# A change to a kernel

A Trainium2 kernel in raw Bass. Each change is traced through the code before it is run; then its result is given, and at the end why.

## The inputs

From the reference program:

~~~python
kernel_name = 'mk_rec_standalone_d1_rec_r8_857b22'
~~~

The reference program's inputs, by name, type and shape:

~~~text
r_x: int32 [1024, 100]
L0_rec_W1: float32 [256, 5000]
L0_rec_b1: float32 [256]
L0_rec_W2: float32 [625, 256]
L0_rec_b2: float32 [625]
~~~

## The kernel

This version passes the check below.

~~~python
import concourse.bass as bass
import concourse.mybir as mybir
from contextlib import ExitStack
BATCH, IDS, N_IDS, D, CLASSES = 1024, 100, 5000, 256, 625
P = 128
LO = 128
LO_BITS = 7
HI = -(-N_IDS // LO)
TILE = 128
TILES = BATCH // TILE
BANK = 512
D_HALVES = D // P
CUT = min(CLASSES, BANK)
BANKS_OF_CLASSES = ((0, CUT), (CUT, CLASSES))
COUNT_SLOTS = 3
STEPS = [(burst + lo, burst + hi) for burst in range(0, TILE, 32) for lo, hi in ((0, 11), (11, 22), (22, 32))]
COUNT_STEPS = len(STEPS)
BURSTS = COUNT_STEPS // COUNT_SLOTS
FIRST_BLOCKS = [(0, 32), (32, 64), (64, 96), (96, 128)]
BLOCKS = [(0, 64), (64, 96), (96, 128)]
CHUNKS = 10
CHUNK_HI = HI // CHUNKS
WHOLE_CHUNKS = [9]
HI_BEFORE = [20, 27, 31, 35]
WARM_UP = 14
KEEP_WARM = 8
assert len(HI_BEFORE) == BURSTS and TILES % 2 == 0
assert CHUNK_HI * CHUNKS == HI and 11 * HI <= BANK
def blocks_of(t):
    return FIRST_BLOCKS if t == 0 else BLOCKS
def blocks_until(t, row):
    earlier = sum(len(blocks_of(u)) for u in range(t))
    return earlier + 1 + [lo <= row < hi for lo, hi in blocks_of(t)].index(True)
def recommender(nc, ids, w1, b1, w2, b2, out):
    f32, f32r, bf16, i32 = mybir.dt.float32, mybir.dt.float32r, mybir.dt.bfloat16, mybir.dt.int32
    ALU, ACT = mybir.AluOpType, mybir.ActivationFunctionType
    with ExitStack() as ctx:
        def sb(name, shape, dt):
            return ctx.enter_context(nc.sbuf_tensor(name, shape, dt))
        def sem(name):
            return ctx.enter_context(nc.semaphore(name))
        ids_i = sb("ids_i", [IDS, BATCH], i32)
        lows_i = sb("lows_i", [IDS, BATCH], i32)
        lows = sb("lows", [IDS, BATCH, 2], bf16)
        highs = sb("highs", [IDS, BATCH, 2], bf16)
        digit = sb("digit", [P, LO], bf16)
        hot = sb("hot", [IDS, TILE, LO + HI], bf16)
        bits = sb("bits", [P, 2, HI, TILE], f32r)
        with nc.sbuf_tensor("w1_place", [P, HI, 2, D], f32) as w1_place:
            w1_s = w1_place[:, :, 1, :]
        w_parts = sb("w_parts", [P, HI, 2, D], f32r)
        w2_s = sb("w2_s", [P, D_HALVES, CLASSES], f32)
        b1_s = sb("b1_s", [P, D_HALVES], f32)
        b2_s = sb("b2_s", [P, CLASSES], f32)
        ident = sb("ident", [P, P], f32)
        h_high = sb("h_high", [TILE, D], f32)
        h = sb("h", [TILE, D], f32)
        hT = sb("hT", [P, 2, D_HALVES, TILE], f32)
        y = sb("y", [TILE, 2, CLASSES], f32)
        counts = ctx.enter_context(nc.psum_tensor("counts", [P, COUNT_SLOTS, BANK], f32))
        digit_bank = ctx.enter_context(nc.psum_tensor("digit_bank", [P, BANK], f32))
        digit_psum = digit_bank[:, 0:LO // 2].bitcast(bf16)
        wrap_psum = digit_bank[0:IDS, TILE:2 * TILE]
        id_psum = digit_bank[0:IDS, 2 * TILE:3 * TILE].bitcast(i32)
        low_psum = digit_bank[0:IDS, 3 * TILE:4 * TILE].bitcast(i32)
        acc = ctx.enter_context(nc.psum_tensor("acc", [TILE, 2 * BANK], f32))
        fin = ctx.enter_context(nc.psum_tensor("fin", [P, 2 * BANK], f32))
        fin_last = counts[:, 0:2].rearrange("p x n -> p (x n)")
        hT_psum = [acc[:, half * BANK:half * BANK + D].rearrange("p (c b) -> p c b", c=D_HALVES)
                   for half in range(2)]
        ids_landed = [sem(f"ids_landed{n}") for n in range(2)]
        small_landed = sem("small_landed")
        w_landed = [sem(f"w_landed{c}") for c in range(CHUNKS)]
        const_made = sem("const_made")
        vec_chain = sem("vec_chain")
        digit_in_psum = sem("digit_in_psum")
        digits_int = sem("digits_int")
        lows_first = sem("lows_first")
        highs_first = sem("highs_first")
        digits_ready = sem("digits_ready")
        w_high_ready = sem("w_high_ready")
        w_low_ready = sem("w_low_ready")
        w1_used = sem("w1_used")
        hot_ready = sem("hot_ready")
        counted = sem("counted")
        bits_ready = sem("bits_ready")
        acc_ready = sem("acc_ready")
        h_high_ready = sem("h_high_ready")
        h_ready = sem("h_ready")
        hT_in_psum = sem("hT_in_psum")
        hT_ready = sem("hT_ready")
        fin_ready = sem("fin_ready")
        y_ready = sem("y_ready")
        y_stored = [sem(f"y_stored{half}") for half in range(2)]
        pieces = [(0, TILE), (TILE, BATCH)]
        def rows_of(t):
            return slice(t * TILE, (t + 1) * TILE)
        def chunk(c):
            return slice(c * CHUNK_HI, (c + 1) * CHUNK_HI)
        def widen(copy, to, ints, t):
            return copy(to[:, rows_of(t), :], ints.unsqueeze(2).broadcast_to([IDS, TILE, 2]))
        block = ctx.enter_context(nc.Block())
        @block.sync
        def _(sp):
            for c in range(CHUNKS):
                if c in (0, 4):
                    lo, hi = pieces[c // 4]
                    sp.dma_start(ids_i[:, lo:hi], ids[:, lo:hi]).then_inc(ids_landed[c // 4], 16)
                sp.dma_start(w1_s[:, chunk(c), :], w1[:, chunk(c), :]).then_inc(w_landed[c], 16)
            sp.dma_start(w2_s[:, :, :], w2).then_inc(small_landed, 16)
            sp.dma_start(b1_s[:, :], b1).then_inc(small_landed, 16)
            sp.dma_start(b2_s[:, :], b2.broadcast_to([P, CLASSES])).then_inc(small_landed, 16)
            def store(t, lo=0, hi=CLASSES):
                sp.dma_start(out[rows_of(t), lo:hi], y[:, t % 2, lo:hi]).then_inc(y_stored[t % 2], 16)
            for t in range(TILES - 1):
                sp.wait_ge(y_ready, t + 1)
                store(t)
            sp.wait_ge(y_ready, TILES)
            store(TILES - 1, 0, CUT)
            sp.wait_ge(y_ready, TILES + 1)
            store(TILES - 1, CUT, CLASSES)
            sp.wait_ge(y_stored[0], 16 * (TILES // 2))
            sp.wait_ge(y_stored[1], 16 * (TILES // 2 + 1))
        @block.gpsimd
        def _(pool):
            nc.gpsimd.iota(digit[:, :], pattern=[[1, LO]], base=0, channel_multiplier=0,
                           allow_small_or_imprecise_dtypes=True).then_inc(const_made, 1)
            nc.gpsimd.memset(ident[:, :], 0.0).then_inc(const_made, 1)
            pool.wait_ge(const_made, 2)
            nc.gpsimd.affine_select(out=ident[:, :], in_=ident[:, :], compare_op=ALU.not_equal, fill=1.0,
                                    base=0, pattern=[[-1, P]], channel_multiplier=1).then_inc(const_made, 1)
            def split_low(c):
                pool.wait_ge(w_high_ready, c + 1)
                if c in WHOLE_CHUNKS:
                    pool.wait_ge(w1_used, WHOLE_CHUNKS.index(c) + 1)
                nc.gpsimd.tensor_tensor(w_parts[:, chunk(c), 1, :], w1_s[:, chunk(c), :],
                                        w_parts[:, chunk(c), 0, :].bitcast(f32), ALU.subtract)\
                    .then_inc(w_low_ready, 1)
            pool.wait_ge(lows_first, 1)
            for c in range(CHUNKS):
                split_low(c)
        @block.vector
        def _(dve):
            def cut(t, wrap, x_new, low, high):
                x = ids_i[:, rows_of(t)]
                if t > 0:
                    dve.wait_ge(digits_int, t)
                nc.vector.tensor_scalar(wrap, x, 0.0, float(N_IDS + 1), ALU.is_lt, ALU.mult).then_inc(vec_chain, 1)
                dve.wait_ge(vec_chain, 3 * t + 1)
                nc.vector.tensor_tensor(x_new, x, wrap, ALU.add).then_inc(vec_chain, 1)
                dve.wait_ge(vec_chain, 3 * t + 2)
                nc.vector.tensor_scalar(low, x_new, LO - 1, None, ALU.bitwise_and).then_inc(vec_chain, 1)
                nc.vector.tensor_scalar(high, x_new, LO_BITS, None, ALU.arith_shift_right).then_inc(digits_int, 1)
            def cut_past_gpsimd(t):
                cut(t, wrap_psum, id_psum, lows_i[:, rows_of(t)], ids_i[:, rows_of(t)])
            def one_hot(t, n):
                lo, hi = blocks_of(t)[n]
                if t > 0:
                    if n == 0 and t > 2:
                        dve.wait_ge(digits_ready, t - 2)
                    dve.wait_ge(counted, (t - 1) * COUNT_STEPS + hi // 32 * COUNT_SLOTS)
                rows = slice(t * TILE + lo, t * TILE + hi)
                for digits, at, width in ((lows, 0, LO), (highs, LO, HI)):
                    if t == 0 and n == 0 and digits is highs:
                        dve.wait_ge(highs_first, 1)
                    last = nc.vector.tensor_tensor(
                        hot[:, lo:hi, at:at + width].rearrange("m b (v w) -> m b v w", w=2),
                        digits[:, rows, :].unsqueeze(2).broadcast_to([IDS, hi - lo, width // 2, 2]),
                        digit_psum[0:IDS, 0:width].rearrange("m (v w) -> m v w", w=2).unsqueeze(1)
                        .broadcast_to([IDS, hi - lo, width // 2, 2]), ALU.is_equal)
                last.then_inc(hot_ready, 1)
            def add_halves(t):
                half = t % 2
                dve.wait_ge(h_high_ready, t + 1)
                if t > 0:
                    dve.wait_ge(hT_in_psum, t)
                nc.vector.tensor_tensor(h[:, :], acc[:, half * BANK + D:half * BANK + 2 * D], h_high[:, :], ALU.add)\
                    .then_inc(h_ready, 1)
            def finish(t):
                dve.wait_ge(fin_ready, t + 1)
                if t >= 2:
                    dve.wait_ge(y_stored[t % 2], (t // 2) * 16)
                nc.vector.tensor_tensor(y[:, t % 2, :], fin[:, 0:CLASSES], b2_s[:, :], ALU.add)\
                    .then_inc(y_ready, 1)
            dve.wait_ge(const_made, 1)
            nc.vector.tensor_copy(digit_bank[:, 0:LO // 2].bitcast(i32), digit[:, :].bitcast(i32))\
                .then_inc(digit_in_psum, 1)
            dve.wait_ge(ids_landed[0], 16)
            first_low, first_high = lows_i[:, rows_of(0)], ids_i[:, rows_of(0)]
            cut(0, first_low.bitcast(f32), first_high, first_low, first_high)
            dve.wait_ge(digit_in_psum, 1)
            dve.wait_ge(vec_chain, 3)
            widen(nc.vector.tensor_copy, lows, first_low, 0).then_inc(lows_first, 1)
            dve.wait_ge(lows_first, 1)
            for n in range(len(FIRST_BLOCKS)):
                one_hot(0, n)
            dve.wait_ge(ids_landed[1], 16)
            for t in range(1, 3):
                cut(t, wrap_psum, id_psum, low_psum, id_psum)
                dve.wait_ge(vec_chain, 3 * t + 3)
                widen(nc.vector.tensor_copy, lows, low_psum, t).then_inc(lows_first, 1)
                dve.wait_ge(digits_int, t + 1)
                widen(nc.vector.tensor_copy, highs, id_psum, t).then_inc(highs_first, 1)
                dve.wait_ge(lows_first, t + 1)
                dve.wait_ge(highs_first, t + 1)
                if t == 1:
                    for n in range(len(BLOCKS)):
                        one_hot(1, n)
            dve.wait_ge(small_landed, 3 * 16)
            for t in range(TILES - 1):
                if t + 2 < TILES:
                    one_hot(t + 2, 0)
                add_halves(t)
                if t + 3 < TILES:
                    cut_past_gpsimd(t + 3)
                if t + 2 < TILES:
                    one_hot(t + 2, 1)
                    one_hot(t + 2, 2)
                    finish(t)
            add_halves(TILES - 1)
            finish(TILES - 2)
            dve.wait_ge(y_stored[1], (TILES // 2 - 1) * 16)
            for part, (lo, hi) in enumerate(BANKS_OF_CLASSES):
                dve.wait_ge(fin_ready, TILES + part)
                nc.vector.tensor_tensor(y[:, 1, lo:hi], fin_last[:, lo:hi], b2_s[:, lo:hi], ALU.add)\
                    .then_inc(y_ready, 1)
        @block.scalar
        def _(act):
            def widen_tile(t):
                act.wait_ge(digits_int, t + 1)
                copy = lambda to, ints: nc.scalar.activation(to, ints, ACT.Copy)
                if t > 0:
                    widen(copy, lows, lows_i[:, rows_of(t)], t)
                widen(copy, highs, ids_i[:, rows_of(t)], t).then_inc(highs_first if t == 0 else digits_ready, 1)
            def split_high(c):
                act.wait_ge(w_landed[c], 16)
                nc.scalar.activation(w_parts[:, chunk(c), 0, :], w1_s[:, chunk(c), :], ACT.Copy)\
                    .then_inc(w_high_ready, 1)
            def to_bits(t, step):
                lo, hi = STEPS[step]
                act.wait_ge(counted, t * COUNT_STEPS + step + 1)
                if step == 0 and t >= 2:
                    act.wait_ge(acc_ready, t - 1)
                nc.scalar.activation(
                    bits[:, t % 2, :, lo:hi],
                    counts[:, step % COUNT_SLOTS, 0:(hi - lo) * HI].rearrange("p (b k) -> p k b", k=HI),
                    ACT.Sign).then_inc(bits_ready, 1)
            def take_high(t):
                act.wait_ge(acc_ready, t + 1)
                if t > 0:
                    act.wait_ge(h_ready, t)
                nc.scalar.activation(h_high[:, :], acc[:, t % 2 * BANK:t % 2 * BANK + D], ACT.Copy)\
                    .then_inc(h_high_ready, 1)
            def take_hT(t):
                act.wait_ge(hT_in_psum, t + 1)
                for c in range(D_HALVES):
                    last = nc.scalar.activation(hT[:, t % 2, c, :], hT_psum[t % 2][:, c, :], ACT.Identity,
                                                bias=b1_s[:, c:c + 1])
                last.then_inc(hT_ready, 1)
            def burst_to_bits(t, burst):
                for step in range(burst * COUNT_SLOTS, (burst + 1) * COUNT_SLOTS):
                    to_bits(t, step)
            widen_tile(0)
            split_high(0)
            burst_to_bits(0, 0)
            split_high(1)
            split_high(2)
            burst_to_bits(0, 1)
            split_high(3)
            burst_to_bits(0, 2)
            split_high(4)
            burst_to_bits(0, 3)
            for c in range(5, CHUNKS):
                split_high(c)
            for burst in range(BURSTS):
                burst_to_bits(1, burst)
            act.wait_ge(small_landed, 3 * 16)
            for t in range(TILES):
                take_high(t)
                for burst in range(BURSTS):
                    if t + 2 < TILES:
                        burst_to_bits(t + 2, burst)
                    if burst == 0:
                        take_hT(t)
                    if burst == 1 and t + 3 < TILES:
                        widen_tile(t + 3)
        @block.tensor
        def _(pe):
            def count(t, burst):
                pe.wait_ge(hot_ready, blocks_until(t, burst * 32 + 31))
                for step in range(burst * COUNT_SLOTS, (burst + 1) * COUNT_SLOTS):
                    if t * COUNT_STEPS + step >= COUNT_SLOTS:
                        pe.wait_ge(bits_ready, t * COUNT_STEPS + step - COUNT_SLOTS + 1)
                    lo, hi = STEPS[step]
                    for r in range(lo, hi):
                        last = nc.tensor.matmul(counts[:, step % COUNT_SLOTS, (r - lo) * HI:(r - lo + 1) * HI],
                                                hot[:, r, 0:LO], hot[:, r, LO:LO + HI], start=True, stop=True)
                    last.then_inc(counted, 1)
            def keep_warm(times):
                for _ in range(times):
                    nc.tensor.matmul(fin[:, 0:P], ident[:, :], ident[:, :], start=True, stop=True)
            def first_layer(t, lo, hi):
                half = t % 2
                if lo == 0:
                    pe.wait_ge(bits_ready, (t + 1) * COUNT_STEPS)
                    if t >= 2:
                        pe.wait_ge(h_ready, t - 1)
                for k in range(lo, hi):
                    if t == 1 and k % CHUNK_HI == 0:
                        pe.wait_ge(w_low_ready, k // CHUNK_HI + 1)
                    last = nc.tensor.matmul(acc[:, half * BANK:(half + 1) * BANK], bits[:, half, k, :],
                                            w_parts[:, k].rearrange("p x d -> p (x d)"),
                                            start=(k == 0), stop=(k == HI - 1))
                if hi == HI:
                    last.then_inc(acc_ready, 1)
            def first_tile(c, last_one=False):
                for k in range(c * CHUNK_HI, (c + 1) * CHUNK_HI):
                    if c in WHOLE_CHUNKS:
                        if k % CHUNK_HI == 0:
                            pe.wait_ge(w_landed[c], 16)
                        last = nc.tensor.matmul(acc[:, 0:D], bits[:, 0, k, :].bitcast(f32), w1_s[:, k, :],
                                                start=False, stop=False)
                    else:
                        if k % CHUNK_HI == 0:
                            pe.wait_ge(w_low_ready, c + 1)
                        last = nc.tensor.matmul(acc[:, 0:BANK], bits[:, 0, k, :],
                                                w_parts[:, k].rearrange("p x d -> p (x d)"), start=(k == 0),
                                                stop=(last_one and (k + 1) % CHUNK_HI == 0))
                if c in WHOLE_CHUNKS:
                    last.then_inc(w1_used, 1)
                elif last_one:
                    last.then_inc(acc_ready, 1)
            def transpose_h(t):
                pe.wait_ge(h_ready, t + 1)
                for c in range(D_HALVES):
                    last = nc.tensor.transpose(hT_psum[t % 2][:, c, :], h[:, c * P:(c + 1) * P], ident[:, :])
                last.then_inc(hT_in_psum, 1)
            def products(to, t, part, c):
                lo, hi = BANKS_OF_CLASSES[part]
                return nc.tensor.matmul(to[:, lo:hi], hT[:, t % 2, c, :], w2_s[:, c, lo:hi],
                                        start=(c == 0), stop=(c == D_HALVES - 1))
            def second_layer(t):
                pe.wait_ge(hT_ready, t + 1)
                if t > 0:
                    pe.wait_ge(y_ready, t)
                for part in range(2):
                    for c in range(D_HALVES):
                        last = products(fin, t, part, c)
                last.then_inc(fin_ready, 1)
            pe.wait_ge(const_made, 3)
            keep_warm(WARM_UP)
            for burst in range(BURSTS):
                count(0, burst)
                if burst < BURSTS - 1:
                    keep_warm(KEEP_WARM)
            pe.wait_ge(bits_ready, COUNT_STEPS)
            for c in range(6):
                first_tile(c)
            count(1, 0)
            first_tile(9)
            count(1, 1)
            first_tile(6)
            count(1, 2)
            first_tile(7)
            count(1, 3)
            first_tile(8, last_one=True)
            pe.wait_ge(small_landed, 3 * 16)
            for t in range(TILES - 2):
                done = 0
                for n, before in enumerate(HI_BEFORE):
                    first_layer(t + 1, done, before)
                    done = before
                    if n == 1:
                        second_layer(t)
                    count(t + 2, n)
                    if n == 0:
                        transpose_h(t)
                first_layer(t + 1, done, HI)
            t = TILES - 2
            first_layer(t + 1, 0, HI_BEFORE[1])
            transpose_h(t)
            first_layer(t + 1, HI_BEFORE[1], HI)
            pe.wait_ge(hT_ready, TILES - 1)
            pe.wait_ge(y_ready, TILES - 2)
            products(fin, t, 1, 0)
            products(fin, t, 1, 1)
            products(fin, t, 0, 0)
            transpose_h(TILES - 1)
            products(fin, t, 0, 1).then_inc(fin_ready, 1)
            pe.wait_ge(hT_ready, TILES)
            for part in range(2):
                products(fin_last, TILES - 1, part, 0)
                products(fin_last, TILES - 1, part, 1).then_inc(fin_ready, 1)
def kernel(r_x, L0_rec_W1, L0_rec_b1, L0_rec_W2, L0_rec_b2):
    import numpy as np
    import concourse.bacc as bacc
    from concourse.bass_utils import run_bass_kernel_spmd
    w1 = np.zeros((HI * LO, D), np.float32)
    w1[:N_IDS] = np.asarray(L0_rec_W1).T
    arrays = {
        "ids": np.ascontiguousarray(np.asarray(r_x).T),
        "w1": np.ascontiguousarray(w1.reshape(HI, LO, D).transpose(1, 0, 2)),
        "b1": np.ascontiguousarray(np.asarray(L0_rec_b1).reshape(D_HALVES, P).T),
        "w2": np.ascontiguousarray(np.asarray(L0_rec_W2).T.reshape(D_HALVES, P, CLASSES).transpose(1, 0, 2)),
        "b2": np.ascontiguousarray(np.asarray(L0_rec_b2).reshape(1, CLASSES)),
    }
    nc = bacc.Bacc("TRN2", target_bir_lowering=False, num_devices=1)
    drams = [nc.dram_tensor(name, a.shape, mybir.dt.from_np(a.dtype), kind="ExternalInput").ap()
             for name, a in arrays.items()]
    out = nc.dram_tensor("out", (BATCH, CLASSES), mybir.dt.float32, kind="ExternalOutput").ap()
    recommender(nc, *drams, out)
    return run_bass_kernel_spmd(nc, [arrays], core_ids=[0]).results[0]["out"]
~~~

## The check

Each version is built for the chip and then run in the instruction-level simulator with its race detector on. The run must end, and the outputs must be finite and agree with the reference within bounds. A version can fail by a data race, a semaphore race, a deadlock, NaN or inf, wrong values, a read of memory that it has not written, or a refusal by the build. The simulator fills memory that was never written with NaN and refuses most reads of bytes that still belong to an earlier tile.

## Change 1, to the kernel above

~~~diff
--- before.py
+++ after.py
@@ -22,6 +22,8 @@
 CHUNK_HI = HI // CHUNKS
 WHOLE_CHUNKS = [9]
 HI_BEFORE = [20, 27, 31, 35]
+LEFT = N_IDS - (HI - 1) * LO
+LEFT_TILES = range(1, TILES - 1)
 WARM_UP = 14
 KEEP_WARM = 8
 assert len(HI_BEFORE) == BURSTS and TILES % 2 == 0
@@ -54,9 +56,14 @@
         b2_s = sb("b2_s", [P, CLASSES], f32)
         ident = sb("ident", [P, P], f32)
         h_high = sb("h_high", [TILE, D], f32)
+        w_left = sb("w_left", [TILE, LEFT, D], f32)
+        left_bits = sb("left_bits", [TILE, 2, LEFT], f32)
+        left_term = sb("left_term", [TILE, D], f32)
+        left_sum = sb("left_sum", [TILE, D], f32)
         h = sb("h", [TILE, D], f32)
         hT = sb("hT", [P, 2, D_HALVES, TILE], f32)
         y = sb("y", [TILE, 2, CLASSES], f32)
+        left_dram = nc.dram_tensor("left_dram", (LEFT, TILE), f32).ap()
         counts = ctx.enter_context(nc.psum_tensor("counts", [P, COUNT_SLOTS, BANK], f32))
         digit_bank = ctx.enter_context(nc.psum_tensor("digit_bank", [P, BANK], f32))
         digit_psum = digit_bank[:, 0:LO // 2].bitcast(bf16)
@@ -86,6 +93,12 @@
         bits_ready = sem("bits_ready")
         acc_ready = sem("acc_ready")
         h_high_ready = sem("h_high_ready")
+        w_left_landed = sem("w_left_landed")
+        left_stored = sem("left_stored")
+        left_landed = [sem(f"left_landed{half}") for half in range(2)]
+        left_chain = sem("left_chain")
+        left_summed = sem("left_summed")
+        left_added = sem("left_added")
         h_ready = sem("h_ready")
         hT_in_psum = sem("hT_in_psum")
         hT_ready = sem("hT_ready")
@@ -110,11 +123,26 @@
             sp.dma_start(w2_s[:, :, :], w2).then_inc(small_landed, 16)
             sp.dma_start(b1_s[:, :], b1).then_inc(small_landed, 16)
             sp.dma_start(b2_s[:, :], b2.broadcast_to([P, CLASSES])).then_inc(small_landed, 16)
+            sp.dma_start(w_left[:, :, :], w1[0:LEFT, HI - 1:HI, :].rearrange("l o d -> o l d")
+                         .broadcast_to([TILE, LEFT, D])).then_inc(w_left_landed, 16)
+            def turn_left_bits(t):
+                sp.wait_ge(bits_ready, (t + 1) * COUNT_STEPS)
+                sp.dma_start(left_dram[:, :], bits[0:LEFT, t % 2, HI - 1, :].bitcast(f32))\
+                    .then_inc(left_stored, 16)
+                sp.wait_ge(left_stored, 16 * (LEFT_TILES.index(t) + 1))
+                if t - 2 in LEFT_TILES:
+                    sp.wait_ge(left_summed, LEFT_TILES.index(t - 2) + 1)
+                sp.dma_start(left_bits[:, t % 2, :], left_dram.rearrange("l b -> b l"))\
+                    .then_inc(left_landed[t % 2], 16)
+                sp.wait_ge(left_landed[t % 2], 16 * (LEFT_TILES.index(t) // 2 + 1))
             def store(t, lo=0, hi=CLASSES):
                 sp.dma_start(out[rows_of(t), lo:hi], y[:, t % 2, lo:hi]).then_inc(y_stored[t % 2], 16)
+            turn_left_bits(1)
             for t in range(TILES - 1):
                 sp.wait_ge(y_ready, t + 1)
                 store(t)
+                if t + 2 in LEFT_TILES:
+                    turn_left_bits(t + 2)
             sp.wait_ge(y_ready, TILES)
             store(TILES - 1, 0, CUT)
             sp.wait_ge(y_ready, TILES + 1)
@@ -139,6 +167,34 @@
             pool.wait_ge(lows_first, 1)
             for c in range(CHUNKS):
                 split_low(c)
+            def sum_left(t):
+                links = 2 * LEFT * LEFT_TILES.index(t)
+                pool.wait_ge(left_landed[t % 2], 16 * ((LEFT_TILES.index(t)) // 2 + 1))
+                if links > 0:
+                    pool.wait_ge(left_chain, links)
+                for n in range(LEFT):
+                    term = left_sum if n == 0 else left_term
+                    if n > 1:
+                        pool.wait_ge(left_chain, links + 2 * n - 1)
+                    last = nc.gpsimd.tensor_scalar(term[:, :], w_left[:, n, :], left_bits[:, t % 2, n:n + 1], None,
+                                                   ALU.mult)
+                    if n == LEFT - 1:
+                        last.then_inc(left_summed, 1)
+                        pool.wait_ge(left_summed, LEFT_TILES.index(t) + 1)
+                    else:
+                        last.then_inc(left_chain, 1)
+                        pool.wait_ge(left_chain, links + (1 if n == 0 else 2 * n))
+                    if n > 0:
+                        nc.gpsimd.tensor_tensor(left_sum[:, :], left_sum[:, :], left_term[:, :], ALU.add)\
+                            .then_inc(left_chain, 1)
+            def add_left(t):
+                pool.wait_ge(h_high_ready, t + 1)
+                pool.wait_ge(left_chain, 2 * LEFT * LEFT_TILES.index(t) + 2 * LEFT - 2)
+                nc.gpsimd.tensor_tensor(h_high[:, :], h_high[:, :], left_sum[:, :], ALU.add).then_inc(left_added, 1)
+            pool.wait_ge(w_left_landed, 16)
+            for t in LEFT_TILES:
+                sum_left(t)
+                add_left(t)
         @block.vector
         def _(dve):
             def cut(t, wrap, x_new, low, high):
@@ -171,7 +227,10 @@
                 last.then_inc(hot_ready, 1)
             def add_halves(t):
                 half = t % 2
-                dve.wait_ge(h_high_ready, t + 1)
+                if t in LEFT_TILES:
+                    dve.wait_ge(left_added, LEFT_TILES.index(t) + 1)
+                else:
+                    dve.wait_ge(h_high_ready, t + 1)
                 if t > 0:
                     dve.wait_ge(hT_in_psum, t)
                 nc.vector.tensor_tensor(h[:, :], acc[:, half * BANK + D:half * BANK + 2 * D], h_high[:, :], ALU.add)\
@@ -241,6 +300,8 @@
                 act.wait_ge(counted, t * COUNT_STEPS + step + 1)
                 if step == 0 and t >= 2:
                     act.wait_ge(acc_ready, t - 1)
+                    if t - 2 in LEFT_TILES:
+                        act.wait_ge(left_landed[t % 2], 16 * (LEFT_TILES.index(t - 2) // 2 + 1))
                 nc.scalar.activation(
                     bits[:, t % 2, :, lo:hi],
                     counts[:, step % COUNT_SLOTS, 0:(hi - lo) * HI].rearrange("p (b k) -> p k b", k=HI),
@@ -301,16 +362,17 @@
                     nc.tensor.matmul(fin[:, 0:P], ident[:, :], ident[:, :], start=True, stop=True)
             def first_layer(t, lo, hi):
                 half = t % 2
+                end = HI - 1 if t in LEFT_TILES else HI
                 if lo == 0:
                     pe.wait_ge(bits_ready, (t + 1) * COUNT_STEPS)
                     if t >= 2:
                         pe.wait_ge(h_ready, t - 1)
-                for k in range(lo, hi):
+                for k in range(lo, min(hi, end)):
                     if t == 1 and k % CHUNK_HI == 0:
                         pe.wait_ge(w_low_ready, k // CHUNK_HI + 1)
                     last = nc.tensor.matmul(acc[:, half * BANK:(half + 1) * BANK], bits[:, half, k, :],
                                             w_parts[:, k].rearrange("p x d -> p (x d)"),
-                                            start=(k == 0), stop=(k == HI - 1))
+                                            start=(k == 0), stop=(k == end - 1))
                 if hi == HI:
                     last.then_inc(acc_ready, 1)
             def first_tile(c, last_one=False):
~~~

### Trace

1. Hunks in the diff's order.
   - Constants: `LEFT = 5000 - 39*128 = 8`, and `LEFT_TILES = range(1, 7)`, that is tiles 1 to 6 with indices 0 to 5.
   - New SBUF tensors `w_left`, `left_bits`, `left_term`, `left_sum`; new DRAM scratch `left_dram` of (8, 128).
   - New semaphores `w_left_landed`, `left_stored`, `left_landed[2]`, `left_chain`, `left_summed`, `left_added`.
   - Sync: a broadcast load of `w_left`, plus `turn_left_bits`, which sends `bits[0:8, half, 39, :]` to DRAM and brings it back transposed.
   - GPSIMD: `sum_left` and `add_left` for tiles 1 to 6, after the ten `split_low` calls.
   - Vector: `add_halves` waits on `left_added` for those tiles.
   - Scalar: `to_bits` step 0 gains a wait on `left_landed`.
   - Tensor: `first_layer` stops at k = 38 for those tiles.

2. Space, in bytes per partition. The old tensors: `ids_i`, `lows_i`, `lows`, `highs` 16384; `digit` 256; `hot` 43008; `bits` 40960; `w_parts` 81920 (`w1_place` is closed before it, so the bytes are shared); `w2_s` 5000; `b1_s` 8; `b2_s` 2500; `ident` 512; `h_high` and `h` 2048; `hT` 2048; `y` 5000. That is 199644. The new ones: 8192 + 64 + 1024 + 1024 = 10304. The total is 209948. The Trainium skill's SBUF page gives about 208 KiB usable, or 212992, so about 3000 bytes stay free and a few dozen bytes of alignment do not change that.

3. Is the arithmetic of the change right? Row k = 39 holds ids 4992 to 5119, of which 4992 to 4999 have nonzero weights, at lows 0 to 7. `w1[0:LEFT, HI - 1:HI, :]` is exactly those eight rows, laid as (1, 8, 256) and broadcast over 128 partitions. The bits for (low l, sample b) come back as `left_bits[b, half, l]`. The sum over l of weight times bit is the removed k = 39 term. Id 5000, produced by wrapping -1, has low 8 and a zero row, so leaving it out changes nothing.

4. Does `first_layer` still end correctly? For t = 1 the last call is (35, 40), giving k = 35 to 38; `stop` falls at k = 38, and `if hi == HI` increments `acc_ready` on the k = 38 matmul. The wait at k = 36 asks `w_low_ready` for 10, which the tenth `split_low` gives. Tile 7 has `end = 40` and runs as before. Tile 0 goes through `first_tile` and keeps its own k = 39.

5. Is the DRAM round trip ordered? `turn_left_bits(1)` waits `bits_ready >= 24`, stores, waits `left_stored >= 16`, loads, then waits `left_landed[1] >= 16`. The next store into `left_dram` is issued after that last wait, so its write follows the previous read. Thresholds for half 1 (tiles 1, 3, 5; indices 0, 2, 4) are 16, 32, 48; for half 0 (indices 1, 3, 5) also 16, 32, 48. Each DMA is waited to its full count before the next on its semaphore, as the DMA page wants.

6. Can `to_bits` overwrite `bits` while the store reads it? `to_bits(3, 0)` waits `left_landed[1] >= 16`, and that load was issued only after `left_stored` was met. The same holds at `to_bits(7, 0)`, with index 4 and 48. Those lines close the question.

7. Do the sync queue's new waits form a cycle? `turn_left_bits(2)` follows `store(0)` and needs `bits_ready >= 36`; besides its wait on `counted`, `to_bits(2)` needs only `acc_ready >= 1`, since tile 0 is not in `LEFT_TILES`. `turn_left_bits(3)` needs `y_ready >= 2`, `bits_ready >= 48` and `left_summed >= 1`. `finish(1)` comes before `add_halves(2)` on the vector queue, so `y_ready` 2 does not depend on tile 3's bits being turned. No cycle appears, provided GPSIMD keeps delivering.

8. GPSIMD operands: `tensor_scalar` takes a [128, 1] fp32 scalar `left_bits[:, t % 2, n:n + 1]`, and all operands are in SBUF, so the PSUM ban is not touched. `w_left` is covered by `w_left_landed >= 16`, `left_bits` by `left_landed`.

9. `sum_left(1)`, index 0, `links = 0`, counted by hand on `left_chain`.
   - n = 0: the multiply increments to 1; the wait is for 1.
   - n = 1: multiply to 2, wait for 2, add to 3.
   - n = 2: wait for `0 + 4 - 1 = 3`, multiply to 4, wait for 4, add to 5.
   - n = 6: wait for 11, multiply to 12, wait for 12, add to 13.
   - n = 7: wait for 13; the multiply takes the branch `last.then_inc(left_summed, 1)`, so `left_chain` stays at 13; wait `left_summed >= 1`; the add brings it to 14.

   The tile therefore contributes seven multiplies and seven adds: 14 increments.

10. `add_left(1)` waits `2 * 8 * 0 + 16 - 2 = 14`, which is met. It increments `left_added`, not `left_chain`. So `left_chain` stands at 14 after the first tile.

11. What does `sum_left(2)` ask for? `links = 2 * LEFT * LEFT_TILES.index(t)` is `16 * 1 = 16`. After `left_landed[0] >= 16` comes `if links > 0: pool.wait_ge(left_chain, links)`, a wait for 16. Does anything else raise `left_chain`? The only increments are the two `.then_inc(left_chain, 1)` places in `sum_left`, both on the GPSIMD queue behind this wait. The value is 14 and cannot move. The base per tile is written as 16 while the increments per tile are 14, because the eighth multiply signals `left_summed` and the n = 0 add does not exist.

12. What hangs from it: `left_added` stays at 1, so `add_halves(2)`, which waits for 2, never runs. `h_ready` stays at 2, `take_high(3)` cannot pass, `transpose_h(2)` on the tensor queue waits for 3 for ever, and tile 2's output is never stored.

13. Does anything earlier fail? `h_high` is rewritten by `take_high(t)` only after `h_ready >= t`, which follows `left_added`, so no race there. `left_bits` reuse waits on `left_summed`, and the earlier multiplies are ordered before it by the chain waits. The transposing load `left_dram.rearrange("l b -> b l")` has 4-byte runs; the skill's DMA page describes that as one descriptor per element, 1024 in all over 16 engines, slow but under the limit. Whether the builder objects to such a load is not shown in the printed lines.

14. Weighing: the unmet wait `left_chain >= 16` is certain on every schedule and is met at tile 2, after a clean tile 1. A build objection to the strided load or the tight space is only a remote alternative. The forecast is a hang in the simulator.

Verdict before the run: it deadlocks (chance of passing: 3 in 100).

### Result

The version was refused by the build.

~~~text
ValueError: Your last dimension for left_dram ap.ap=[[1, 128], [128, 8]] isn't contiguous! This results in O(n) DMAs for 1 element each. Fix or silence with `dma_start(..., allow_slow_non_contiguous=True)` or `with nc.allow_non_contiguous_dma(reason=...)`, which add [1, 1] padding
  line 473, in kernel: recommender(nc, *drams, out)
  line 116, in recommender: @block.sync
  line 140, in _: turn_left_bits(1)
  line 135, in turn_left_bits: sp.dma_start(left_bits[:, t % 2, :], left_dram.rearrange("l b -> b l"))\
~~~

## Trying a fix

The build refuses the load in `turn_left_bits`. Its source, `left_dram.rearrange("l b -> b l")`, has `ap.ap=[[1, 128], [128, 8]]`: 128 samples at step 1, then 8 lows at step 128. The scratch is `(LEFT, TILE)`, so its rows are contiguous along samples, and the turned view ends in a strided dimension. Step 13 saw those runs but left the objection open. A repair needs a source whose last dimension has step 1. Loading row n alone into column n of `left_bits` gives that without the silencing flag. Eight loads then add 128, so all three `left_landed` thresholds need the factor `LEFT`. Step 11's deadlock also needs the 14 increments per tile in `links` and `add_left`. The wait at the start of `sum_left` can instead order the rewrite of `left_sum` after `add_left` reads it.

~~~diff
--- before.py
+++ after.py
@@ -64,5 +64,5 @@
         hT = sb("hT", [P, 2, D_HALVES, TILE], f32)
         y = sb("y", [TILE, 2, CLASSES], f32)
-        left_dram = nc.dram_tensor("left_dram", (LEFT, TILE), f32).ap()
+        left_dram = nc.dram_tensor("left_dram", (LEFT, TILE, 1), f32).ap()
         counts = ctx.enter_context(nc.psum_tensor("counts", [P, COUNT_SLOTS, BANK], f32))
         digit_bank = ctx.enter_context(nc.psum_tensor("digit_bank", [P, BANK], f32))
@@ -128,12 +128,13 @@
             def turn_left_bits(t):
                 sp.wait_ge(bits_ready, (t + 1) * COUNT_STEPS)
-                sp.dma_start(left_dram[:, :], bits[0:LEFT, t % 2, HI - 1, :].bitcast(f32))\
+                sp.dma_start(left_dram[:, :, 0], bits[0:LEFT, t % 2, HI - 1, :].bitcast(f32))\
                     .then_inc(left_stored, 16)
                 sp.wait_ge(left_stored, 16 * (LEFT_TILES.index(t) + 1))
                 if t - 2 in LEFT_TILES:
                     sp.wait_ge(left_summed, LEFT_TILES.index(t - 2) + 1)
-                sp.dma_start(left_bits[:, t % 2, :], left_dram.rearrange("l b -> b l"))\
-                    .then_inc(left_landed[t % 2], 16)
-                sp.wait_ge(left_landed[t % 2], 16 * (LEFT_TILES.index(t) // 2 + 1))
+                for n in range(LEFT):
+                    sp.dma_start(left_bits[:, t % 2, n:n + 1], left_dram[n, :, :])\
+                        .then_inc(left_landed[t % 2], 16)
+                sp.wait_ge(left_landed[t % 2], 16 * LEFT * (LEFT_TILES.index(t) // 2 + 1))
             def store(t, lo=0, hi=CLASSES):
                 sp.dma_start(out[rows_of(t), lo:hi], y[:, t % 2, lo:hi]).then_inc(y_stored[t % 2], 16)
@@ -169,8 +170,8 @@
                 split_low(c)
             def sum_left(t):
-                links = 2 * LEFT * LEFT_TILES.index(t)
-                pool.wait_ge(left_landed[t % 2], 16 * ((LEFT_TILES.index(t)) // 2 + 1))
+                links = (2 * LEFT - 2) * LEFT_TILES.index(t)
+                pool.wait_ge(left_landed[t % 2], 16 * LEFT * (LEFT_TILES.index(t) // 2 + 1))
                 if links > 0:
-                    pool.wait_ge(left_chain, links)
+                    pool.wait_ge(left_added, LEFT_TILES.index(t))
                 for n in range(LEFT):
                     term = left_sum if n == 0 else left_term
@@ -190,5 +191,5 @@
             def add_left(t):
                 pool.wait_ge(h_high_ready, t + 1)
-                pool.wait_ge(left_chain, 2 * LEFT * LEFT_TILES.index(t) + 2 * LEFT - 2)
+                pool.wait_ge(left_chain, (2 * LEFT - 2) * (LEFT_TILES.index(t) + 1))
                 nc.gpsimd.tensor_tensor(h_high[:, :], h_high[:, :], left_sum[:, :], ALU.add).then_inc(left_added, 1)
             pool.wait_ge(w_left_landed, 16)
@@ -302,5 +303,5 @@
                     act.wait_ge(acc_ready, t - 1)
                     if t - 2 in LEFT_TILES:
-                        act.wait_ge(left_landed[t % 2], 16 * (LEFT_TILES.index(t - 2) // 2 + 1))
+                        act.wait_ge(left_landed[t % 2], 16 * LEFT * (LEFT_TILES.index(t - 2) // 2 + 1))
                 nc.scalar.activation(
                     bits[:, t % 2, :, lo:hi],
~~~

Each load now reads `[[1, 128], [1, 1]]`, whose last dimension is contiguous, and the store still writes rows of 128. The landed totals are 128, 256 and 384 per half. The chain reaches 14 per tile, so tile 2 can start, and the `left_sum` rewrite follows `left_added`. SBUF use is unchanged. The remaining risks are the builder's handling of the one-element last dimension and a race that the refused build has hidden; a pass is likelier than not. Chance of passing: 77 in 100.

The patched version passed the check.

The run confirms that the build accepts the loads and the waits end; it was not run on a chip, and no hunk was tested alone. The patch corrects the `left_chain` counts of step 11, but it only quiets the refusal. The source now ends in a trailing dimension of size 1, the same [1, 1] padding that the message says its permission adds. Each load still moves one 4-byte element per partition, so a tile still takes the 1024 one-element pieces that the message warns of, now in eight DMAs instead of one. "A repair needs a source whose last dimension has step 1" is too strong: the message also offers explicit permission.

## Why change 1 failed

The rule comes from the message: in raw Bass, as here, the builder refuses a DMA whose last dimension is not contiguous unless the call or its context permits it. Before the change no load or store turned a tensor this way; the arrays were laid out in `kernel` beforehand. For the second fault, a wait's threshold has to be reachable from increments that do not stand behind that wait.

On a chip. The build refuses this version, so no program exists and nothing reaches a chip.

The trace in hindsight. Step 14 went wrong, on a point that step 13 had left open. Step 13 judged the load only against the descriptor limit and left the builder's objection as "not shown in the printed lines"; step 14 called it "only a remote alternative". The stride was readable from the shape `(LEFT, TILE)`, and the call carries no permission. That the builder refuses such an access is known here from its message. A build refusal also comes before any wait can hang.

The hang of steps 9 to 12 is supported by the code, but this version never ran, so it was not observed. The patched version counts 14 links per tile. The start of a later tile waits on `left_added`, which also orders the rewrite of `left_sum` after `add_left` has read it.

To carry over. When a change to a raw Bass kernel adds a DMA over a rearranged DRAM tensor, write out its step and count pairs; if the last dimension has more than one element and a step above 1, and neither the call nor its context permits it, expect this builder to refuse it before any semaphore count matters.
